# Shared-expert units rescheduled around the routed rounds, and output stores moved to another queue

A Trainium2 kernel in raw Bass, reviewed for correctness before it was run.

## The reference

~~~python
import numpy as np
import jax
import jax.numpy as jnp
def _softmax(x, axis=-1):
    return jax.nn.softmax(x, axis=axis)
def _gelu(x):
    return jax.nn.gelu(x, approximate=True)
def _silu(x):
    return jax.nn.silu(x)
def _sigmoid(x):
    return jax.nn.sigmoid(x)
def _layernorm(x, axis=-1, eps=1e-05):
    m = jnp.mean(x, axis=axis, keepdims=True)
    v = jnp.var(x, axis=axis, keepdims=True)
    return (x - m) / jnp.sqrt(v + eps)
def _scatter_add(tgt, idx, src, axis=0):
    return tgt.at[idx].add(src)
def _segment_sum(src, seg, n):
    return jax.ops.segment_sum(src, seg, n)
kernel_name = 'mk_seq_postln_d1_jaxref_r8_12b81b'
def setup_inputs(seed: int=0):
    np.random.seed(seed)
    _w = jnp.asarray
    def _L0_attn_setup():
        import jax, jax.numpy as jnp
        import numpy as np
        _J6 = jnp.array([[0, 0, 0, 0, 0, 1], [0, 0, 0, 0, -1, 0], [0, 0, 0, 1, 0, 0], [0, 0, 1, 0, 0, 0], [0, -1, 0, 0, 0, 0], [1, 0, 0, 0, 0, 0]], dtype=jnp.float32)
        _PAIRS = [(0, 1), (0, 2), (0, 3), (1, 2), (1, 3), (2, 3)]
        _H = 16
        _SCALE = 6.0 ** (-0.5)
        def _plucker_lines(p1, p2):
            parts = [p1[..., i] * p2[..., j] - p1[..., j] * p2[..., i] for i, j in _PAIRS]
            lines = jnp.stack(parts, axis=-1)
            n = jnp.linalg.norm(lines, axis=-1, keepdims=True)
            return lines / jnp.maximum(n, 1e-12)
        key = jax.random.key(seed)
        ks = jax.random.split(key, 9)
        B, T, D, H = (2, 256, 128, _H)
        std = 0.02
        return {'x': jax.random.normal(ks[0], (B, T, D), jnp.float32), 'W1_q': jax.random.normal(ks[1], (4 * H, 2 * D), jnp.float32) * std, 'W2_q': jax.random.normal(ks[2], (4 * H, 2 * D), jnp.float32) * std, 'W1_k': jax.random.normal(ks[3], (4 * H, D), jnp.float32) * std, 'W2_k': jax.random.normal(ks[4], (4 * H, D), jnp.float32) * std, 'Wv': jax.random.normal(ks[5], (D, D), jnp.float32) * std, 'bv': jnp.zeros((D,), jnp.float32), 'Wo': jax.random.normal(ks[6], (D, D), jnp.float32) * std, 'bo': jnp.zeros((D,), jnp.float32)}
    _L0_attn_in = _L0_attn_setup()
    def _L0_ffn_setup():
        import jax, jax.numpy as jnp
        import numpy as np
        B, S, H, I, E_ROUTED, TOP_K = (8, 256, 128, 256, 8, 2)
        def _expert(x, Wg, Wu, Wd):
            return jax.nn.silu(x @ Wg.T) * (x @ Wu.T) @ Wd.T
        key = jax.random.key(seed)
        ks = jax.random.split(key, 9)
        s = 0.02
        return {'x': jax.random.normal(ks[0], (B, S, H), dtype=jnp.float32), 'Wg_s': jax.random.normal(ks[1], (I, H), dtype=jnp.float32) * s, 'Wu_s': jax.random.normal(ks[2], (I, H), dtype=jnp.float32) * s, 'Wd_s': jax.random.normal(ks[3], (H, I), dtype=jnp.float32) * s, 'Wg': jax.random.normal(ks[4], (E_ROUTED, I, H), dtype=jnp.float32) * s, 'Wu': jax.random.normal(ks[5], (E_ROUTED, I, H), dtype=jnp.float32) * s, 'Wd': jax.random.normal(ks[6], (E_ROUTED, H, I), dtype=jnp.float32) * s, 'Wr': jax.random.normal(ks[7], (E_ROUTED, H), dtype=jnp.float32) * s, 'rb': jnp.zeros((E_ROUTED,), dtype=jnp.float32)}
    _L0_ffn_in = _L0_ffn_setup()
    _d = {'L0_attn_x': _L0_attn_in['x'], 'L0_attn_W1_q': _L0_attn_in['W1_q'], 'L0_attn_W2_q': _L0_attn_in['W2_q'], 'L0_attn_W1_k': _L0_attn_in['W1_k'], 'L0_attn_W2_k': _L0_attn_in['W2_k'], 'L0_attn_Wv': _L0_attn_in['Wv'], 'L0_attn_bv': _L0_attn_in['bv'], 'L0_attn_Wo': _L0_attn_in['Wo'], 'L0_attn_bo': _L0_attn_in['bo'], 'L0_ffn_Wg_s': _L0_ffn_in['Wg_s'], 'L0_ffn_Wu_s': _L0_ffn_in['Wu_s'], 'L0_ffn_Wd_s': _L0_ffn_in['Wd_s'], 'L0_ffn_Wg': _L0_ffn_in['Wg'], 'L0_ffn_Wu': _L0_ffn_in['Wu'], 'L0_ffn_Wd': _L0_ffn_in['Wd'], 'L0_ffn_Wr': _L0_ffn_in['Wr'], 'L0_ffn_rb': _L0_ffn_in['rb']}
    _x0 = _d['L0_attn_x']
    _d['L0_attn_x'] = jax.random.normal(jax.random.fold_in(jax.random.key(seed), 1), (16, 512, 128), dtype=_x0.dtype)
    del _x0
    return _d
def reference(L0_attn_x, L0_attn_W1_q, L0_attn_W2_q, L0_attn_W1_k, L0_attn_W2_k, L0_attn_Wv, L0_attn_bv, L0_attn_Wo, L0_attn_bo, L0_ffn_Wg_s, L0_ffn_Wu_s, L0_ffn_Wd_s, L0_ffn_Wg, L0_ffn_Wu, L0_ffn_Wd, L0_ffn_Wr, L0_ffn_rb):
    def _L0_attn_ref(x, W1_q, W2_q, W1_k, W2_k, Wv, bv, Wo, bo):
        import jax, jax.numpy as jnp
        import numpy as np
        _J6 = jnp.array([[0, 0, 0, 0, 0, 1], [0, 0, 0, 0, -1, 0], [0, 0, 0, 1, 0, 0], [0, 0, 1, 0, 0, 0], [0, -1, 0, 0, 0, 0], [1, 0, 0, 0, 0, 0]], dtype=jnp.float32)
        _PAIRS = [(0, 1), (0, 2), (0, 3), (1, 2), (1, 3), (2, 3)]
        _H = 16
        _SCALE = 6.0 ** (-0.5)
        def _plucker_lines(p1, p2):
            parts = [p1[..., i] * p2[..., j] - p1[..., j] * p2[..., i] for i, j in _PAIRS]
            lines = jnp.stack(parts, axis=-1)
            n = jnp.linalg.norm(lines, axis=-1, keepdims=True)
            return lines / jnp.maximum(n, 1e-12)
        B, T, D = x.shape
        H = _H
        dh = D // H
        x_prev = jnp.pad(x[:, :-1, :], ((0, 0), (1, 0), (0, 0)))
        bg = jnp.concatenate([x, x_prev], axis=-1)
        q1 = (bg @ W1_q.T).reshape(B, T, H, 4)
        q2 = (bg @ W2_q.T).reshape(B, T, H, 4)
        k1 = (x @ W1_k.T).reshape(B, T, H, 4)
        k2 = (x @ W2_k.T).reshape(B, T, H, 4)
        q = _plucker_lines(q1, q2).transpose(0, 2, 1, 3)
        k = _plucker_lines(k1, k2).transpose(0, 2, 1, 3)
        Jk = k @ _J6.T
        logits = jnp.einsum('bhtc,bhsc->bhts', q, Jk) * _SCALE
        causal = jnp.tril(jnp.ones((T, T), dtype=bool))
        logits = jnp.where(causal[None, None], logits, -jnp.inf)
        attn = jax.nn.softmax(logits, axis=-1)
        v = (x @ Wv.T + bv).reshape(B, T, H, dh).transpose(0, 2, 1, 3)
        o = jnp.einsum('bhts,bhsd->bhtd', attn, v)
        o = o.transpose(0, 2, 1, 3).reshape(B, T, D)
        return o @ Wo.T + bo
    def _L0_ffn_ref(x, Wg_s, Wu_s, Wd_s, Wg, Wu, Wd, Wr, rb):
        import jax, jax.numpy as jnp
        import numpy as np
        B, S, H, I, E_ROUTED, TOP_K = (8, 256, 128, 256, 8, 2)
        def _expert(x, Wg, Wu, Wd):
            return jax.nn.silu(x @ Wg.T) * (x @ Wu.T) @ Wd.T
        shared = _expert(x, Wg_s, Wu_s, Wd_s)
        logits = jnp.einsum('bsh,eh->bse', x, Wr) + rb
        probs = jax.nn.sigmoid(logits)
        scores, idx = jax.lax.top_k(probs, TOP_K)
        cw = (jax.nn.one_hot(idx, E_ROUTED, dtype=x.dtype) * scores[..., None]).sum(-2)
        out = shared
        for e in range(E_ROUTED):
            out = out + cw[..., e:e + 1] * _expert(x, Wg[e], Wu[e], Wd[e])
        return out
    x = L0_attn_x
    x = _layernorm(x + _L0_attn_ref(x, L0_attn_W1_q, L0_attn_W2_q, L0_attn_W1_k, L0_attn_W2_k, L0_attn_Wv, L0_attn_bv, L0_attn_Wo, L0_attn_bo), axis=-1)
    x = _layernorm(x + _L0_ffn_ref(x, L0_ffn_Wg_s, L0_ffn_Wu_s, L0_ffn_Wd_s, L0_ffn_Wg, L0_ffn_Wu, L0_ffn_Wd, L0_ffn_Wr, L0_ffn_rb), axis=-1)
    return x
_drawn_inputs = setup_inputs
def setup_inputs(seed=0):
    import zlib
    import numpy as np
    out = dict(_drawn_inputs(seed))
    spreads = {'L0_attn_bv': (0.0, 0.352), 'L0_attn_bo': (0.0, 0.1), 'L0_ffn_rb': (0.0, 0.8)}
    factors = {'L0_attn_W1_q': 8.0,
     'L0_attn_W2_q': 8.0,
     'L0_attn_W1_k': 8.0,
     'L0_attn_W2_k': 8.0,
     'L0_attn_Wv': 8.0,
     'L0_ffn_Wg_s': 6.799,
     'L0_ffn_Wu_s': 6.698,
     'L0_ffn_Wd_s': 6.644,
     'L0_ffn_Wg': 8.0,
     'L0_ffn_Wu': 8.0,
     'L0_ffn_Wd': 8.0,
     'L0_ffn_Wr': 8.0}
    for name, (base, spread) in spreads.items():
        noise = np.random.default_rng([zlib.crc32(name.encode()), seed]).standard_normal(out[name].shape)
        drawn = base * np.exp(spread * noise) if base else spread * noise
        out[name] = jnp.asarray(drawn.astype(out[name].dtype))
    for name, factor in factors.items():
        out[name] = (out[name] * factor).astype(out[name].dtype)
    return out
~~~

## The kernel before

This version passed the check below.

Parts that the change does not touch are left out, as marked.

~~~python
import concourse.bass as bass
from concourse import mybir
from contextlib import ExitStack
FP32 = mybir.dt.float32
FP16 = mybir.dt.float16
I32 = mybir.dt.int32
ALU = mybir.AluOpType
ACT = mybir.ActivationFunctionType
AX = mybir.AxisListType
P = 128
T = 512
NT = T // P
H = 16
DH = P // H
HP = H // 4
LINE = 6
FEAT = 32
HH = 2 * H
SPLIT_UP = 1024.0
SCALE = 6.0 ** -0.5
NE = 8
FF = 256
EPS = 1e-5
UP = 64.0
H_UP = 8.0
ROOT_SEED = 1596983876.0
ROOT_FIRST = 2.8
ROOT_GAIN = 1.8020301831312877
ROOT_SCALE = -0.375 / ROOT_GAIN ** 5
ROW = P + 2
UNIT = 2 * P
CHUNK = 1024
NCHUNK = 5
PIECES = {
# ... lines 35 to 40 left out
BANK_MATE = {(2, 2): (0, 2), (3, 2): (1, 2)}
SQUARES = {
# ... lines 43 to 48 left out
def spread(ap, dim, n):
    shape = list(ap.shape)
    shape[dim] = n
    return ap.broadcast_to(shape)
def block_program(nc, x, bo, rb, w_attention, w_experts, out):
    NB = x.shape[0]
    ctx = ExitStack()
    with ctx:
        def sb(name, shape, dt=FP32):
            return ctx.enter_context(nc.sbuf_tensor(name, shape, dt))
        def pb(name, shape, dt=FP32):
            return ctx.enter_context(nc.psum_tensor(name, shape, dt))
        def sem(name):
            return ctx.enter_context(nc.semaphore(name))
# ... lines 63 to 68 left out
        NX = NE + 1
        w_T = sb("w_T", [P, NX + 1, 2, 6, P], FP16)
        def w_raw(e):
            return w_T[:, e + 1].rearrange("p w k n -> p (w k n)").bitcast(FP32)
        xrow = sb("xrow", [P, 2, NT, 2, ROW])
        slot_i = sb("slot_i", [P, 2, 2, NT], I32)
# ... lines 75 to 85 left out
        stats = sb("stats", [P, NT, 6])
        meanvar = sb("meanvar", [P, NT, 2])
        vareps = sb("vareps", [P, NT])
        rstd = sb("rstd", [P, NT])
        x1 = sb("x1", [P, 2, NT, P])
        x1T = sb("x1T", [P, 2, 2, T], FP16)
        wr_T = sb("wr_T", [P, 2, NE], FP16)
        rb_bc = sb("rb_bc", [P, NE])
        rb4 = sb("rb4", [P, NT, NE])
        iota_i = sb("iota_i", [P, NT, NE], I32)
        iota_e = sb("iota_e", [P, NT, NE])
        tri = sb("tri", [P, P], FP16)
        ones16 = sb("ones16", [P, P], FP16)
        picks = sb("picks", [P, NT, NE], FP16)
        rt = {n: sb("rt_" + n, [P, NT, NE]) for n in ("logit", "prob", "eq", "cand", "rest", "slot")}
        one = sb("one", [P, 2, NT, NE])
        oneslot = sb("oneslot", [P, 2, NT, NE])
        rmax = sb("rmax", [P, 2, NT])
        rmin = sb("rmin", [P, NT])
        slot_f = sb("slot_f", [P, 2, NT])
        place_i = sb("place_i", [P, 2, NT], I32)
        EARLY = 20
        SLOTS = 8
        MID_SLOT = EARLY // 2 % (SLOTS // 2)
        xT_sh = sb("xT_sh", [P, SLOTS // 2, 2, T], FP16)
        x1_in = sb("x1_in", [P, SLOTS // 2, NT, P])
        NRT = 2 * NB * T // UNIT + NE
        unit_f = sb("unit_f", [P, NRT])
        unit_first = sb("unit_first", [P, NRT])
        unit_i = sb("unit_i", [P, 2, NRT], I32)
        base8 = sb("base8", [P, NE])
        upto8 = sb("upto8", [P, NE, NE])
        powers = sb("powers", [P, 6])
        def sb_a(name, shape, dt=FP32):
            return attention.enter_context(nc.sbuf_tensor(name, shape, dt))
        x_in = sb_a("x_in", [P, 2, NT, P])
        xT = sb_a("xT", [P, T + 1])
        p12 = sb_a("p12", [P, 2, 2, NT, H, 4])
        prodA = sb_a("prodA", [P, NT * HH, LINE])
        prodB = sb_a("prodB", [P, NT * HH, LINE])
        nrm = sb_a("nrm", [P, NT * HH])
        rs_c = sb_a("rs_c", [P, NT * HH])
        rs_a = sb_a("rs_a", [P, NT * HH])
        rs_b = sb_a("rs_b", [P, NT * HH])
        w_allT = sb_a("w_allT", [P, 4 * P])
        w_prevT = w_allT[:, 3 * P:4 * P]
# ... lines 132 to 137 left out
        NTOK = NB * T
        CAP = NTOK + UNIT
        TAIL = NE * CAP
        x1_dram = nc.dram_tensor("x1_scratch", (NB, T, P), FP32).ap()
        x1T_dram = nc.dram_tensor("x1T_scratch", (NB, P, 2, T), FP16).ap()
        rows_dram = nc.dram_tensor("rows_scratch", (TAIL + UNIT, ROW), FP32).ap()
        z_dram = nc.dram_tensor("z_scratch", (2 * NTOK, P), FP32).ap()
        S = [pb(f"S{i}", [P, CHUNK]) for i in range(2)]
        O = [pb(f"O{i}", [P, T]) for i in range(2)]
        W0 = pb("W0", [P, T])
        W1 = pb("W1", [P, T])
        W = [W0, W1]
# ... lines 150 to 173 left out
        NMASK = sum(len(v) for v in SQUARES.values())
        NPROD = 6
        CONSTS = 11 + NE
        CONSTS2 = 9 + NE
        PEEL = 4
        def over_batches(eng, body):
            body(0, 0, True, False)
            for b in range(1, PEEL):
                body(b, b % 2, False, False)
            with eng.Fori(PEEL // 2, NB // 2 - 1) as i:
                body(2 * i, 0, False, False)
                body(2 * i + 1, 1, False, False)
# ... lines 186 to 197 left out
        def dispatch(pool, c, par, tiles, choices=(0, 1)):
# ... lines 199 to 201 left out
            for t in tiles:
                for k in choices:
                    pool.indirect_dma_start(
                        out=rows_dram, in_=xrow[:, par, t, k, :], in_offset=None,
                        out_offset=bass.IndirectOffsetOnAxis(ap=slot_i[:, par, k, t:t + 1], axis=0),
                        bounds_check=TAIL - 1, oob_is_err=False).then_inc(rows_out[par], 16)
        def products(dst, many, one):
# ... lines 209 to 215 left out
        NSH = NTOK // UNIT
        ROUND = 14
        NRING = 12
        TURN = NRING // 2
        MIDS = ROUND - NRING
        ROUNDS = NRT // NRING
        ZRING = 4
        phase2 = ctx.enter_context(ExitStack())
        def sb2(name, shape, dt=FP32):
            return phase2.enter_context(nc.sbuf_tensor(name, shape, dt))
# ... lines 226 to 229 left out
        acc = sb2("acc", [P, NTOK // P, P])
        rows = sb2("rows", [P, NRING, 2, ROW])
        y = sb2("y", [P, NRING, 2, P])
        sch = {n: sb2("sch_" + n, [P, NE]) for n in ("count", "units", "end", "gap")}
        sch_i = sb2("sch_i", [P, NE], I32)
        sch_sum = sb2("sch_sum", [P, NE, NE])
        slot_end = sb2("slot_end", [P, NE], I32)
        past = sb2("past", [P, 2, NRT, NE])
        unit_expert = sb2("unit_expert", [P, NRT])
        unit_gap = sb2("unit_gap", [P, NRT])
        turn_parts = sb2("turn_parts", [P, NRT // TURN, TURN])
        turn_f = sb2("turn_f", [P, NRT // TURN])
        turn_experts = sb2("turn_experts", [P, NRT // TURN], I32)
        unit_row = sb2("unit_row", [P, NRT], I32)
        z = sb2("z", [P, ZRING, 2, NT, P])
        stats2 = sb2("stats2", [P, 2 * NT, 6])
        meanvar2 = sb2("meanvar2", [P, 2, 2 * NT, 2])
# ... lines 247 to 249 left out
        eps8 = sb2("eps8", [P, 2 * NT])
        res = sb2("res", [P, 2, 2 * NT, P])
        consts2 = sem("consts2"); w_hi = sem("w_hi"); w_lo = sem("w_lo")
        slot_end_done = sem("slot_end_done"); table_done = sem("table_done")
        pads_out = sem("pads_out")
        sh_in = [sem(f"sh_in{r}") for r in range(SLOTS // 2)]
        rt_in = [sem(f"rt_in{r}") for r in range(NRING)]
        xT2_full = sem("xT2_full"); xT2_read = sem("xT2_read")
        gu_full = sem("gu_full"); gate_silu = sem("gate_silu"); hid_done = sem("hid_done"); hi_done = sem("hi_done")
        lo_done = sem("lo_done"); down_full = sem("down_full"); acc_done = sem("acc_done")
        y_ready = sem("y_ready"); z_out = [sem(f"z_out{r}") for r in range(NRING)]
        z_in = [sem(f"z_in{r}") for r in range(ZRING)]; zsum_done = sem("zsum_done"); tot_done = sem("tot_done")
        eps_set = sem("eps_set"); stats2_done = sem("stats2_done"); aggr_done = sem("aggr_done")
        var2_done = sem("var2_done"); rstd2_done = sem("rstd2_done"); shift_done = sem("shift_done")
        res_done = sem("res_done"); res_out = [sem(f"res_out{k}") for k in range(4)]
        stats_step = sem("stats_step")
        SHARED = NE
        def place_in_round(q):
            return q + q // TURN
        def is_shared(p):
            return p % (TURN + 1) == TURN
        def slot_at(p):
            return p // (TURN + 1) if is_shared(p) else p - p // (TURN + 1)
        def number_at(i, p):
            return EARLY + MIDS * i + slot_at(p) if is_shared(p) else NRING * i + slot_at(p)
        def unit_at(i, p):
            return EARLY + ROUND * i + p
        def back(i, p, n):
            return (i, p - n) if p >= n else (i - 1, p - n + ROUND)
        def early_at(i, p):
            return isinstance(i, int) and i < 0
        def over_rounds(eng, routed, shared):
            def round_of(i):
                for p in range(ROUND):
                    (shared if is_shared(p) else routed)(i, p)
            round_of(0)
            with eng.Fori(1, ROUNDS - 1) as i:
                round_of(i)
            round_of(ROUNDS - 1)
        assert NSH == EARLY + MIDS * ROUNDS and NRT == NRING * ROUNDS and NRING == 2 * TURN and ROUND == 14
        NPAIR = NB // 2
        def over_pairs(eng, body):
            body(0, 0, 0)
            body(1, 1, 0)
            with eng.Fori(1, NPAIR // 2) as i:
                body(2 * i, 0, i)
                body(2 * i + 1, 1, i)
        assert NB % 4 == 0 and ZRING == 4
        block = ctx.enter_context(nc.Block())
        @block.sync
        def _(sp):
            sp.dma_start(w_allT[:, :], w_attention[:, 0:4 * P]).then_inc(w_in, 16)
            for dst, src in loads:
                sp.dma_start(dst, src).then_inc(wts_in, 16)
            for par in range(2):
                sp.sem_inc(x1_out[par], 16)
                sp.sem_inc(x1T_out[par], 16)
            for e in range(NX):
                sp.dma_start(w_raw(e), w_experts[e]).then_inc(w2_in[e], 16)
            def body(b, par, first, last):
                if routes(b):
                    store_x1(b - 2, par)
                    store_x1T(b - 2, par)
            def store_x1(c, par):
                sp.wait_ge(x1_done, c + 1)
                sp.dma_start(x1_dram[bass.ds(c, 1)].rearrange("a (t p) d -> p (a t) d", p=P), x1[:, par])\
                    .then_inc(x1_out[par], 16)
            def store_x1T(c, par):
                sp.wait_ge(x1T_read, c + 1)
                sp.dma_start(x1T_dram[bass.ds(c, 1)].rearrange("a p s n -> p (a s) n"), x1T[:, par])\
                    .then_inc(x1T_out[par], 16)
            over_batches(sp, body)
            def load_shared(b, slot):
                sp.dma_start(xT_sh[:, slot], x1T_dram[bass.ds(b, 1)].rearrange("a p s n -> p (a s) n"))\
                    .then_inc(sh_in[slot], 16)
                sp.dma_start(x1_in[:, slot], x1_dram[bass.ds(b, 1)].rearrange("o (a p) d -> p (o a) d", p=P))\
                    .then_inc(sh_in[slot], 16)
            def load_early(b):
                sp.wait_ge(x1_out[b % 2], 16 * (b // 2 + 1) + 16)
                sp.wait_ge(x1T_out[b % 2], 16 * (b // 2 + 1) + 16)
                if 2 * b >= SLOTS:
                    sp.wait_ge(acc_done, 2 * b + 2 - SLOTS)
                load_shared(b, b % (SLOTS // 2))
            def store_pads():
                sp.wait_ge(slot_end_done, 1)
                for e in range(NE):
                    at = sp.value_load(slot_end[0:1, e:e + 1], min_val=e * CAP, max_val=e * CAP + NTOK)
                    sp.dma_start(rows_dram[bass.ds(at, UNIT)].rearrange("(a p) w -> p a w", p=P), pad_rows[:, :, :])\
                        .then_inc(pads_out, 16)
            def shared(i, p):
                if slot_at(p) == 0:
                    first = isinstance(i, int) and i == 0
                    sp.wait_ge(acc_done, 2 * (EARLY // 2 - SLOTS // 2) + 2 if first else number_at(i, p))
                    load_shared(EARLY // 2 + i, MID_SLOT)
            def routed(i, p):
                q, n = slot_at(p), number_at(i, p)
                if not (isinstance(i, int) and i == 0):
                    sp.wait_ge(z_out[q], 2 * 16 * i)
                at = sp.value_load(unit_row[0:1, bass.ds(n, 1)], min_val=0, max_val=TAIL)
                sp.dma_start(rows[:, q], rows_dram[bass.ds(at, UNIT)].rearrange("(a p) w -> p a w", p=P))\
                    .then_inc(rt_in[q], 16)
            for b in range(4):
                load_early(b)
            store_x1(NB - 2, 0)
            store_x1T(NB - 2, 0)
            load_early(4)
            store_x1(NB - 1, 1)
            store_x1T(NB - 1, 1)
            load_early(5)
            load_early(6)
            store_pads()
            for b in range(7, EARLY // 2):
                load_early(b)
            for par in range(2):
                sp.wait_ge(x1T_out[par], 16 * NB // 2 + 16)
                sp.wait_ge(x1_out[par], 16 * NB // 2 + 16)
                sp.wait_ge(rows_out[par], 2 * NT * 16 * NB // 2 + 16)
            sp.wait_ge(pads_out, 16 * NE)
            sp.wait_ge(table_done, 1)
            over_rounds(sp, routed, shared)
            for q in range(NRING):
                sp.wait_ge(z_out[q], 2 * 16 * ROUNDS)
            def load_z(b, r):
                for k in range(2):
                    sp.dma_start(z[:, r, k], z_dram[bass.ds(b * T + k * NTOK, T)].rearrange("(t p) d -> p t d", p=P))\
                        .then_inc(z_in[r], 16)
            for b in range(ZRING):
                load_z(b, b)
            def refill(b, r):
                sp.wait_ge(tot_done, b + 1)
                load_z(b + ZRING, r)
            with sp.Fori(0, NB // ZRING - 1) as i:
                for r in range(ZRING):
                    refill(ZRING * i + r, r)
            for k in range(4):
                sp.wait_ge(res_out[k], 16 * NB // 4)
        @block.gpsimd
        def _(pool):
            steps = [0]
            def then_wait(ins):
                steps[0] += 1
                ins.then_inc(pool_step, 1)
                pool.wait_ge(pool_step, steps[0])
            pool.memset(ident[:, :], 0.0).then_inc(pool_step, 1)
            pool.memset(ident16[:, :], 0.0).then_inc(pool_step, 1)
            pool.wait_ge(pool_step, 2)
            for m in (ident, ident16):
                pool.affine_select(out=m[:, :], in_=m[:, :], compare_op=ALU.not_equal, fill=1.0, base=0,
                                   pattern=[[-1, P]], channel_multiplier=1).then_inc(consts, 1)
            pool.memset(minus_half[:, :], -0.5).then_inc(consts, 1)
            pool.memset(xT[:, 0:1], 0.0).then_inc(consts, 1)
            pool.memset(feat[:, :, :], 0.0).then_inc(consts, 1)
            pool.memset(v_aug[:, :, :, :, :], 0.0).then_inc(pool_step, 1)
            pool.wait_ge(pool_step, 3)
            for par in range(2):
                pool.memset(v_aug[:, par, :, :, DH:DH + 1].rearrange("p t h o -> p (t h) o"), 1.0)\
# ... lines 406 to 438 left out
            for k, step in enumerate((1, UNIT)):
                pool.iota(unit_i[:, k, :], pattern=[[step, NRT]], base=0, channel_multiplier=0).then_inc(pool_step, 1)
            pool.memset(upto8[:, :, :], 1.0).then_inc(pool_step, 1)
            steps[0] = 6
# ... lines 443 to 445 left out
            pool.affine_select(out=upto8[:, :, :], in_=upto8[:, :, :], compare_op=ALU.is_ge, fill=0.0, base=0,
                               pattern=[[1, NE], [-1, NE]], channel_multiplier=0).then_inc(consts2, 1)
            for r in range(TURN):
                pool.memset(powers[:, r:r + 1], float(NE ** r)).then_inc(consts2, 1)
            for e in range(NE):
# ... lines 451 to 506 left out
            def inv_std_pair(p, r):
                pool.wait_ge(var2_done, p + 1)
                if not (isinstance(p, int) and p < 2):
                    pool.wait_ge(res_done, 2 * (p - 1))
                pool.tensor_tensor(rstd2[:, r, :], vareps2[:, r, :], minus_half[:, :], ALU.pow).then_inc(rstd2_done, 1)
            def pair(p, r, i):
# ... lines 513 to 520 left out
        def _(pe):
# ... lines 522 to 561 left out
            MATES = len(BANK_MATE)
            SECOND = next(iter(BANK_MATE))
# ... lines 564 to 744 left out
            over_batches(pe, body)
            def gate_up(u, r, xT, e):
                if not (isinstance(u, int) and u < 2):
                    pe.wait_ge(hid_done, u - 1)
# ... lines 749 to 753 left out
            def weights(e, w, k):
                if isinstance(e, int):
                    return w_T[:, 0, w, k, :]
                return w_T[:, 1:NX, w, k, :][:, bass.ds(e, 1), :].rearrange("p o n -> p (o n)")
            def down(u, r, e):
                pe.wait_ge(lo_done, u + 1)
                par = r % 2
# ... lines 761 to 783 left out
            def wait_emptied(i, p):
                if early_at(i, p):
                    pe.wait_ge(acc_done, unit_at(i, p) + 1)
                elif is_shared(p):
                    pe.wait_ge(acc_done, number_at(i, p) + 1)
                else:
                    pe.wait_ge(y_ready, number_at(i, p) + 1)
            def down_at(i, p):
                wait_emptied(*back(i, p, 2))
                if early_at(i, p) or is_shared(p):
                    e = SHARED
                else:
                    e = expert_of(turn["before" if p % (TURN + 1) == TURN - 1 else "now"], slot_at(p) % TURN)
                down(unit_at(i, p), p, e)
            def columns_of(slot, half):
                return xT_sh[:, slot, :, half * UNIT:(half + 1) * UNIT]
            def gate_up_early(m):
                pe.wait_ge(sh_in[m // 2 % (SLOTS // 2)], 32 * (m // SLOTS + 1))
                if m < 2:
                    pe.wait_ge(s_exp, NCHUNK * HP * NB - 1 + m)
                gate_up(m, m, columns_of(m // 2 % (SLOTS // 2), m % 2), SHARED)
            def down_early(m):
                if m < 2:
                    pe.wait_ge(o_read, HP * NB - 1 + m)
                else:
                    pe.wait_ge(acc_done, m - 1)
                down(m, m, SHARED)
            def early(m):
                gate_up_early(m)
                down_early(m - 2)
            def routed(i, p):
                q, n, u = slot_at(p), number_at(i, p), unit_at(i, p)
                if not (isinstance(n, int) and n == NRT - 1):
                    transposes(n + 1, (q + 1) % NRING, i if q + 1 < NRING else i + 1)
                if p % (TURN + 1) == 0:
                    t = 2 * i + p // (TURN + 1)
                    if not (isinstance(t, int) and t == 0):
                        turn["before"] = experts_of(t - 1)
                    turn["now"] = experts_of(t)
                pe.wait_ge(xT2_read, n + 1)
                gate_up(u, p, xT_rt[:, q % 2], expert_of(turn["now"], q % TURN))
                down_at(*back(i, p, 2))
            def shared(i, p):
                j = slot_at(p)
                pe.wait_ge(sh_in[MID_SLOT], 32 * (i + 1 + EARLY // SLOTS))
                gate_up(unit_at(i, p), p, columns_of(MID_SLOT, j), SHARED)
                down_at(*back(i, p, 2))
            turn = {}
            pe.wait_ge(w_lo, NX)
# ... lines 833 to 837 left out
            gate_up_early(1)
            for t in range(NT):
                transpose_out(NB - 1, t, False)
            pe.wait_ge(outT_read, NT * NB - 1)
            ranks(NB - 2)
            transpose_o(NB - 1)
            early(2)
            project_out(NB - 1)
            for m in (3, 4, 5):
                early(m)
            transpose_x1(NB - 1, 1, NB - 1, NB - 1, True)
            early(6)
            router(NB - 1, 1)
            early(7)
            ranks(NB - 1)
            for m in range(8, EARLY):
                early(m)
            pe.wait_ge(table_done, 1)
            transposes(0, 0, 0)
            over_rounds(pe, routed, shared)
            turn["before"] = turn["now"]
            for p in (ROUND - 2, ROUND - 1):
                down_at(ROUNDS - 1, p)
        @block.scalar
        def _(act):
            def copy_points(c, half):
                act.wait_ge(pts_full, 2 * c + half + 1)
                if half == 0:
                    act.wait_ge(prodB_done, NPROD * c)
                    act.wait_ge(prodB_read, c)
                act.copy(p12[:, :, :, 2 * half:2 * half + 2].rearrange("p a s t h c -> p (a s) t (h c)"),
                         W[(half + 1) % 2][:, :].rearrange("p (t a n) -> p a t n", t=2, a=4)).then_inc(pts_read, 1)
            def copy_values(c, par):
                act.wait_ge(val_full, c + 1)
                act.copy(v_aug[:, par, :, :, 0:DH].rearrange("p t h d -> p (t h) d"),
                         W0[:, :].rearrange("p (n d) -> p n d", d=DH)).then_inc(val_read, 1)
            def exps(b, g, chunks):
                for c in chunks:
                    n = HP * b + g
                    act.wait_ge(s_full, NCHUNK * n + c + 1)
                    if c == 0 and not (isinstance(n, int) and n < 2):
                        act.wait_ge(pv_done, n - 1)
                    act.activation(probs[:, g % 2, c, :], S[(g + c) % 2][:, :], ACT.Exp,
                                   scale=-SCALE / SPLIT_UP ** 2).then_inc(s_exp, 1)
# ... lines 882 to 896 left out
            def load_x(c, par):
                act.wait_ge(xres_done, c - 1) if not (isinstance(c, int) and c < 2) else None
                act.dma_start(x_in[:, par], x[bass.ds(c, 1)].rearrange("a (t p) d -> p (a t) d", p=P))\
                    .then_inc(xin_in[par], 16)
            load_x(0, 0)
# ... lines 902 to 949 left out
            copy_x1T(NB - 2, 0)
            def send(i, p):
                q = slot_at(p)
                act.wait_ge(down_full, unit_at(i, p) + 1)
                act.wait_ge(rt_in[q], 16 * (i + 1))
                for a in range(2):
                    ins = act.activation(y[:, q, a, :], O[p % 2][:, a * P:(a + 1) * P], ACT.Copy,
                                         scale=rows[:, q, a, P:P + 1])
                ins.then_inc(y_ready, 1)
            def gate(u, r):
                act.wait_ge(gu_full, u + 1)
                if not (isinstance(u, int) and u < 2):
# ... lines 962 to 964 left out
            def early(m):
                gate(m, m)
                if m >= 1:
                    high_half(m - 1, m - 1)
            def unit(i, p):
                gate(unit_at(i, p), p)
                high_half(unit_at(i, p) - 1, p - 1)
                i3, p3 = back(i, p, 3)
                if not early_at(i3, p3) and not is_shared(p3):
                    send(i3, p3)
            def high_half(u, r):
                act.wait_ge(hid_done, u + 1)
                if not (isinstance(u, int) and u < 2):
                    act.wait_ge(down_full, u - 1)
                act.copy(hid16[:, r % 2, 0, :], hid[:, r % 2, :]).then_inc(hi_done, 1)
            tanh_logits(NB - 2)
            early(0)
            copy_out(NB - 1, 3)
            early(1)
            copy_oT(NB - 1)
            for m in range(2, 6):
                early(m)
            copy_x1T(NB - 1, 1)
            early(6)
            tanh_logits(NB - 1)
            for m in range(7, EARLY):
                early(m)
            over_rounds(act, unit, unit)
            high_half(unit_at(ROUNDS - 1, ROUND - 1), ROUND - 1)
            for p in range(ROUND - 3, ROUND - 1):
                send(ROUNDS - 1, p)
            def pair(p, r, i):
                act.wait_ge(shift_done, p + 1)
                for h in range(2):
                    b = 2 * p + h
                    if not (isinstance(p, int) and p < 2):
                        act.wait_ge(res_out[2 * r + h], 16 * i)
                    for t in range(NT):
                        src = acc[:, bass.ds(NT * b + t, 1), :].rearrange("p o d -> p (o d)")
                        c = NT * h + t
                        ins = act.activation(res[:, r, c, :], src, ACT.Identity, scale=rstd2[:, r, c:c + 1],
                                             bias=shift2[:, r, c:c + 1])
                    ins.then_inc(res_done, 1)
                    act.wait_ge(res_done, b + 1)
                    act.dma_start(out[bass.ds(b, 1)].rearrange("a (t p) d -> p (a t) d", p=P), res[:, r, NT * h:NT * (h + 1)])\
                        .then_inc(res_out[2 * r + h], 16)
            over_pairs(act, pair)
        @block.vector
        def _(dve):
            base, count = [0], [0]
            def chain(ins):
                ins.then_inc(dve_step, 1)
                count[0] += 1
                dve.wait_ge(dve_step, base[0] + count[0])
            dve.wait_ge(w_in, 16)
            both = w_allT[:, 0:2 * P].rearrange("p (j s h c) -> p j s h c", j=2, s=2, c=4)
            for cols in (both[:, :, 0, :, 1], both[:, :, 1, :, 0],
                         w_prevT.rearrange("p (s h c) -> p s h c", s=2, c=4)[:, :, :, 1]):
                dve.tensor_scalar(cols, cols, -1.0, None, ALU.mult).then_inc(signs_done, 1)
            def spread_bias():
                dve.wait_ge(wts_in, 16 * len(loads))
                dve.tensor_copy(bv_cols[:, :], spread(bv_col, 1, P)).then_inc(bv_spread, 1)
            def small_constants():
                dve.wait_ge(consts, CONSTS)
                dve.tensor_scalar(wr_T[:, 0, :], wr_cols, UP, None, ALU.mult).then_inc(rank_read, 1)
                dve.tensor_copy(iota_e[:, :, :], iota_i[:, :, :])
                dve.tensor_copy(rb4[:, :, :], spread(rb_bc[:, :].rearrange("p (o e) -> p o e", o=1), 1, NT))
# ... lines 1032 to 1267 left out
            def place_units():
# ... lines 1269 to 1272 left out
                chain(dve.scalar_tensor_tensor(out=turn_parts[:, :, :],
                                               in0=unit_expert[:, :].rearrange("p (i r) -> p i r", r=TURN),
                                               scalar=float(NE - 1),
                                               in1=spread(powers[:, :].rearrange("p (o r) -> p o r", o=1), 1, NRT // TURN),
                                               op0=ALU.min, op1=ALU.mult))
                chain(dve.tensor_reduce(turn_f[:, :], turn_parts[:, :, :], AX.X, ALU.add))
                dve.tensor_copy(turn_experts[:, :], turn_f[:, :]).then_inc(table_done, 1)
            def copy_xT(n, q, i):
                dve.wait_ge(xT2_full, n + 1)
                if not (isinstance(n, int) and n < 2):
                    i2, q2 = (i, q - 2) if q >= 2 else (i - 1, q - 2 + NRING)
                    dve.wait_ge(gu_full, unit_at(i2, place_in_round(q2)) + 1)
                dve.tensor_copy(xT_rt[:, q % 2].rearrange("p s m -> p (s m)"), W[q % 2][:, 0:UNIT].bitcast(FP16))\
                    .then_inc(xT2_read, 1)
            def add_shared(u, m, r, slot, half):
                dve.wait_ge(down_full, u + 1)
                dst = acc[:, bass.ds(2 * m, 2), :] if not isinstance(m, int) else acc[:, 2 * m:2 * m + 2, :]
                dve.scalar_tensor_tensor(out=dst.rearrange("p a d -> p (a d)"), in0=O[r % 2][:, 0:UNIT],
                                         scalar=1.0 / (UP * H_UP), in1=x1_in[:, slot, 2 * half:2 * half + 2].rearrange("p a d -> p (a d)"),
                                         op0=ALU.mult, op1=ALU.add).then_inc(acc_done, 1)
            def add_at(i, p):
                if early_at(i, p):
                    m = unit_at(i, p)
                    add_shared(m, m, m, m // 2 % (SLOTS // 2), m % 2)
                elif is_shared(p):
                    add_shared(unit_at(i, p), number_at(i, p), p, MID_SLOT, slot_at(p))
            def hidden(u, par):
                dve.wait_ge(gate_silu, u + 1)
                dve.scalar_tensor_tensor(out=hid[:, par, :], in0=silu[:, par, :], scalar=H_UP / UP ** 2,
                                         in1=S[par][:, 2 * UNIT:4 * UNIT], op0=ALU.mult, op1=ALU.mult)\
                    .then_inc(hid_done, 1)
            def early(m):
                if m >= 3:
                    add_shared(m - 3, m - 3, m - 3, (m - 3) // 2 % (SLOTS // 2), (m - 3) % 2)
                if m >= 1:
                    low_half(m - 1, 1 - m % 2)
                hidden(m, m % 2)
            def unit(i, p):
                u = unit_at(i, p)
                if not is_shared(p):
                    q, n = slot_at(p), number_at(i, p)
                    if not (isinstance(n, int) and n == NRT - 1):
                        copy_xT(n + 1, (q + 1) % NRING, i if q + 1 < NRING else i + 1)
                add_at(*back(i, p, 3))
                low_half(u - 1, 1 - p % 2)
                hidden(u, p % 2)
            def low_half(u, par):
                dve.wait_ge(hi_done, u + 1)
                dve.tensor_tensor(hid16[:, par, 1, :], hid[:, par, :], hid16[:, par, 0, :], ALU.subtract)\
# ... lines 1322 to 1326 left out
            early(1)
            early(2)
            residual(NB - 1, 1)
            variance(NB - 1)
            early(3)
            norm_out(NB - 1, 1)
            split(NB - 1, 1)
            for m in (4, 5, 6):
                early(m)
            read_logits(NB - 1)
            choose(NB - 1, 1)
            slots(NB - 1, 1)
            number_units()
            early(7)
            compare_units()
            early(8)
            place_units()
            for m in range(9, EARLY):
                early(m)
            copy_xT(0, 0, 0)
            over_rounds(dve, unit, unit)
            low_half(unit_at(ROUNDS - 1, ROUND - 1), (ROUND - 1) % 2)
            add_at(ROUNDS - 1, ROUND - 1)
            def add_routed(b, slot):
                dve.wait_ge(zsum_done, b + 1)
                batch = acc[:, bass.ds(NT * b, NT), :]
                dve.tensor_tensor(batch, batch, z[:, slot, 0], ALU.add).then_inc(tot_done, 1)
            def statistics(b, h):
                dve.wait_ge(tot_done, b + 1)
                dve.sem_inc(parted, 1)
                for t in range(NT):
                    src = acc[:, bass.ds(NT * b + t, 1), :].rearrange("p o d -> p (o d)")
                    ins = dve.bn_stats(stats2[:, NT * h + t, :], src)
                ins.then_inc(stats2_done, 1)
            def aggregate(b, r, h):
                dve.wait_ge(stats2_done, b + 1)
                dve.sem_inc(parted, 1)
                for t in range(NT * h, NT * (h + 1)):
                    ins = dve.bn_aggr(meanvar2[:, r, t, :], stats2[:, t, :])
                ins.then_inc(aggr_done, 1)
            def shift_pair(p, r):
                dve.wait_ge(rstd2_done, p + 1)
                dve.scalar_tensor_tensor(out=shift2[:, r, :], in0=meanvar2[:, r, :, 0], scalar=-1.0, in1=rstd2[:, r, :],
                                         op0=ALU.mult, op1=ALU.mult).then_inc(shift_done, 1)
            def pair(p, r, i):
# ... lines 1372 to 1384 left out
_INS = ["L0_attn_x", "L0_attn_bo", "L0_ffn_rb"]
def attention_columns(np, W1_q, W2_q, W1_k, W2_k, Wv, Wo, Wr, bv):
# ... lines 1387 to 1389 left out
    parts += [Wv.T, W1_q[:, P:2 * P].T, W2_q[:, P:2 * P].T, Wo.T, Wr.T, bv.reshape(P, 1)]
    return np.concatenate(parts, axis=1)
def contraction_first(np, gate, up, down):
    parts = [w.T.reshape(P, 2, P) for w in (gate, up)] + [down.T.reshape(2, P, P).transpose(1, 0, 2)]
    return np.concatenate(parts, axis=1).reshape(P, 6 * P)
def kernel(**inputs):
    import numpy as np
    import concourse.bacc as bacc
    from concourse.bass_utils import run_bass_kernel_spmd
    nc = bacc.Bacc("TRN2", target_bir_lowering=False, num_devices=1)
    arrays, args = {}, []
    for name in _INS:
        a = np.ascontiguousarray(inputs[name])
        arrays[f"in_{name}"] = a
        args.append(nc.dram_tensor(f"in_{name}", a.shape, mybir.dt.from_np(a.dtype), kind="ExternalInput").ap())
    names = ["L0_attn_" + n for n in ("W1_q", "W2_q", "W1_k", "W2_k", "Wv", "Wo")] + ["L0_ffn_Wr", "L0_attn_bv"]
    arrays["in_w_attention"] = np.ascontiguousarray(attention_columns(np, *(np.asarray(inputs[n]) for n in names)))
    args.append(nc.dram_tensor("in_w_attention", arrays["in_w_attention"].shape, FP32, kind="ExternalInput").ap())
# ... lines 1408 to 1410 left out
    args.append(nc.dram_tensor("in_w_experts", arrays["in_w_experts"].shape, FP32, kind="ExternalInput").ap())
    shape = inputs["L0_attn_x"].shape
    out = nc.dram_tensor("out_0", shape, FP32, kind="ExternalOutput").ap()
    block_program(nc, *args, out)
    return run_bass_kernel_spmd(nc, [arrays], core_ids=[0]).results[0]["out_0"]
~~~

## The change

Two of the 32 shared-expert units leave the early stretch and run after the last routed round, so that the matmul and activation engines have work while the last routed rows are sent and scattered. `EARLY` falls from 20 to 18, `LATE` is 2, and the last batch is loaded into a free slot (`LATE_SLOT`) for those two units. The final output stores move from the scalar engine to the sync queue, interleaved with the refills of the `z` ring, so that the scalar engine no longer waits on its own results before issuing a DMA.

~~~diff
--- before.py
+++ after.py
@@ -103,11 +103,13 @@
         rmax = sb("rmax", [P, 2, NT])
         rmin = sb("rmin", [P, NT])
         slot_f = sb("slot_f", [P, 2, NT])
         place_i = sb("place_i", [P, 2, NT], I32)
-        EARLY = 20
+        EARLY = 18
+        LATE = 2
         SLOTS = 8
         MID_SLOT = EARLY // 2 % (SLOTS // 2)
+        LATE_SLOT = (EARLY // 2 + 1) % (SLOTS // 2)
         xT_sh = sb("xT_sh", [P, SLOTS // 2, 2, T], FP16)
         x1_in = sb("x1_in", [P, SLOTS // 2, NT, P])
         NRT = 2 * NB * T // UNIT + NE
         unit_f = sb("unit_f", [P, NRT])
@@ -273,8 +275,10 @@
         def number_at(i, p):
             return EARLY + MIDS * i + slot_at(p) if is_shared(p) else NRING * i + slot_at(p)
         def unit_at(i, p):
             return EARLY + ROUND * i + p
+        def late_at(j):
+            return EARLY + ROUND * ROUNDS + j
         def back(i, p, n):
             return (i, p - n) if p >= n else (i - 1, p - n + ROUND)
         def early_at(i, p):
             return isinstance(i, int) and i < 0
@@ -285,9 +289,9 @@
             round_of(0)
             with eng.Fori(1, ROUNDS - 1) as i:
                 round_of(i)
             round_of(ROUNDS - 1)
-        assert NSH == EARLY + MIDS * ROUNDS and NRT == NRING * ROUNDS and NRING == 2 * TURN and ROUND == 14
+        assert NSH == EARLY + MIDS * ROUNDS + LATE and NRT == NRING * ROUNDS and NRING == 2 * TURN and ROUND == 14
         NPAIR = NB // 2
         def over_pairs(eng, body):
             body(0, 0, 0)
             body(1, 1, 0)
@@ -366,8 +370,10 @@
                 sp.wait_ge(rows_out[par], 2 * NT * 16 * NB // 2 + 16)
             sp.wait_ge(pads_out, 16 * NE)
             sp.wait_ge(table_done, 1)
             over_rounds(sp, routed, shared)
+            sp.wait_ge(acc_done, EARLY)
+            load_shared(NB - 1, LATE_SLOT)
             for q in range(NRING):
                 sp.wait_ge(z_out[q], 2 * 16 * ROUNDS)
             def load_z(b, r):
                 for k in range(2):
@@ -377,11 +383,20 @@
                 load_z(b, b)
             def refill(b, r):
                 sp.wait_ge(tot_done, b + 1)
                 load_z(b + ZRING, r)
-            with sp.Fori(0, NB // ZRING - 1) as i:
+            def store(b, r):
+                sp.wait_ge(res_done, b + 1)
+                sp.dma_start(out[bass.ds(b, 1)].rearrange("a (t p) d -> p (a t) d", p=P), res[:, r // 2, NT * (r % 2):NT * (r % 2 + 1)])\
+                    .then_inc(res_out[r], 16)
+            for r in range(ZRING):
+                refill(r, r)
+            with sp.Fori(1, NB // ZRING - 1) as i:
                 for r in range(ZRING):
                     refill(ZRING * i + r, r)
+                    store(ZRING * (i - 1) + r, r)
+            for b in range(NB - 2 * ZRING, NB):
+                store(b, b % ZRING)
             for k in range(4):
                 sp.wait_ge(res_out[k], 16 * NB // 4)
         @block.gpsimd
         def _(pool):
@@ -855,10 +870,15 @@
             pe.wait_ge(table_done, 1)
             transposes(0, 0, 0)
             over_rounds(pe, routed, shared)
             turn["before"] = turn["now"]
-            for p in (ROUND - 2, ROUND - 1):
-                down_at(ROUNDS - 1, p)
+            pe.wait_ge(sh_in[LATE_SLOT], 32 * (1 + len(range(LATE_SLOT, EARLY // 2, SLOTS // 2))))
+            for j in range(LATE):
+                gate_up(late_at(j), j, columns_of(LATE_SLOT, j), SHARED)
+                down_at(ROUNDS - 1, ROUND - 2 + j)
+            for j in range(LATE):
+                wait_emptied(ROUNDS - 1, ROUND - 2 + j)
+                down(late_at(j), j, SHARED)
         @block.scalar
         def _(act):
             def copy_points(c, half):
                 act.wait_ge(pts_full, 2 * c + half + 1)
@@ -989,11 +1009,13 @@
             tanh_logits(NB - 1)
             for m in range(7, EARLY):
                 early(m)
             over_rounds(act, unit, unit)
-            high_half(unit_at(ROUNDS - 1, ROUND - 1), ROUND - 1)
-            for p in range(ROUND - 3, ROUND - 1):
-                send(ROUNDS - 1, p)
+            for j in range(LATE):
+                gate(late_at(j), j)
+                high_half(late_at(j) - 1, 1 - j)
+                send(ROUNDS - 1, ROUND - 3 + j)
+            high_half(late_at(LATE - 1), LATE - 1)
             def pair(p, r, i):
                 act.wait_ge(shift_done, p + 1)
                 for h in range(2):
                     b = 2 * p + h
@@ -1004,11 +1026,8 @@
                         c = NT * h + t
                         ins = act.activation(res[:, r, c, :], src, ACT.Identity, scale=rstd2[:, r, c:c + 1],
                                              bias=shift2[:, r, c:c + 1])
                     ins.then_inc(res_done, 1)
-                    act.wait_ge(res_done, b + 1)
-                    act.dma_start(out[bass.ds(b, 1)].rearrange("a (t p) d -> p (a t) d", p=P), res[:, r, NT * h:NT * (h + 1)])\
-                        .then_inc(res_out[2 * r + h], 16)
             over_pairs(act, pair)
         @block.vector
         def _(dve):
             base, count = [0], [0]
@@ -1344,10 +1363,15 @@
             for m in range(9, EARLY):
                 early(m)
             copy_xT(0, 0, 0)
             over_rounds(dve, unit, unit)
-            low_half(unit_at(ROUNDS - 1, ROUND - 1), (ROUND - 1) % 2)
+            for j in range(LATE):
+                low_half(late_at(j) - 1, 1 - j)
+                hidden(late_at(j), j)
             add_at(ROUNDS - 1, ROUND - 1)
+            low_half(late_at(LATE - 1), LATE - 1)
+            for j in range(LATE):
+                add_shared(late_at(j), EARLY + MIDS * ROUNDS + j, j, LATE_SLOT, j)
             def add_routed(b, slot):
                 dve.wait_ge(zsum_done, b + 1)
                 batch = acc[:, bass.ds(NT * b, NT), :]
                 dve.tensor_tensor(batch, batch, z[:, slot, 0], ALU.add).then_inc(tot_done, 1)
~~~

## The check

The check is the build for the chip, then a run in the instruction-level simulator with its race detector on. The run must end, and the outputs must be finite and agree with the reference within bounds. The ways it can end:

A. it passes
B. a data race: two accesses to the same memory (SBUF, PSUM or DRAM) that nothing orders, a PSUM bank conflict among them
C. a semaphore race: a wait that different increments can meet, or an increment or clear that is not ordered with a wait and can change what the wait sees
D. deadlock or hang: instructions wait on each other for ever, whether the build finds the cycle, the simulator stops, or the run times out
E. NaN or inf turns up in an output or on the way
F. wrong values: finite, but they differ from the reference by more than the check allows
G. a read of memory that was never written or still holds another tile's data, or an access out of bounds
H. the build refuses the kernel: no space, an operand or instruction that the hardware rules do not allow, or a check of the builder such as low-precision accumulation
I. the chip stops the program with an error

## The review, before the run

The numbers are NB = 16, NSH = 32, NRT = 72, ROUNDS = 6 and MIDS = 2. 18 + 12 + 2 = 32, so the assert holds. Early units cover batches 0–8, the middle units 9–14 and the late units 15.

**Slots and `sh_in`.**
- `MID_SLOT` = 9 % 4 = 1. Its early loads are batches 1 and 5, so the wait `32 * (i + 1 + EARLY // SLOTS)` = 32(i+3) is exact.
- The first middle load waits for `acc_done` ≥ 2·(9−4)+2 = 12, which is batch 5's units 10 and 11. Later ones wait for 18+2i, which is both units of the previous round.
- `LATE_SLOT` = 2. Its early loads are batches 2 and 6, so `len(range(2, 9, 4))` = 2 and PE waits for 96, the third load.
- The late load overwrites batch 6 (units 12, 13) behind `sp.wait_ge(acc_done, EARLY)`, where 14 would do. `x1_out` and `x1T_out` for batch 15 were waited on before the rounds.
- DVE reads `x1_in` behind `down_full`, which follows PE's `sh_in` wait.

**Hand-over from early units to rounds.** `unit_at(-1, 11..13)` gives 15, 16 and 17. 18 and 14 are even, so unit parity still matches `p % 2`.

**Late units 102 and 103, engine by engine.**
- PE: `gate_up`(102) needs `hid_done` ≥ 101. `down`(100) needs `y_ready` ≥ 70 and `lo_done` ≥ 101. `gate_up`(103) needs `hid_done` ≥ 102. `down`(101) needs `y_ready` ≥ 71 and `lo_done` ≥ 102. Then `down`(102) needs `y_ready` ≥ 72, and `down`(103) needs `acc_done` ≥ 30.
- ACT: gate 102, high 101, send p=11 (`y_ready` 71), gate 103, high 102, send p=12 (72), high 103.
- DVE: low 101, hidden 102, low 102, hidden 103, add 101 (`acc_done` 30), low 103, add 102, add 103.
- Send p=11 needs only `down`(99), already issued. High 102 needs `down`(100), issued before `gate_up`(103). High 103 needs `down`(101). No cycle.
- `O[0]` is rewritten only after send p=12, and `O[1]` only after the add of unit 101. `S[0]` and `S[1]` are rewritten only after hidden 100 and hidden 101. No two engines share a bank unordered.
- `hid`, `hid16` and `silu` keep the order of the loop body, with parities `1 - j` and `j` correct.
- `turn["before"] = turn["now"]` still precedes the down for p=12, whose branch selects "before". The down for p=13 is shared.

**`acc`.** Late numbers are 30 and 31, the tokens of batch 15. `add_routed`(15) comes on DVE after many self-waits on `tot_done`, so the same-engine read after write is ordered.

**Output stores.**
- Refills 0–3 are unrolled. The loop i = 1, 2 refills 4–11 and stores 0–7, and the tail stores 8–15. All 16 loads and 16 stores occur once.
- `res[:, r // 2, NT * (r % 2):...]` with r = b % 4 names the half ACT wrote, and `res_out[r]` equals `res_out[2 * r + h]` on ACT. ACT waits 16·i before rewriting, i being the earlier stores of that slot. The final wait of 64 is met.
- Dropping ACT's own `res_done` wait is safe because SP now waits `res_done` ≥ b+1 before reading. The increment sits on the last of four in-order activations.

**Deadlock in the tail**, the place that deserves the least trust. SP now runs refills and stores in one order. Store(b−4) follows refill(b), which needs `tot_done` ≥ b+1. ACT's batch b already needs the statistics of its own pair, so this holds before ACT waits for that store. In the other direction, the load of batch b+4 sits behind store(b−5). DVE and Pool would have to run more than four pairs ahead to close a cycle, and `meanvar2` and `rstd2` hold two pairs. The bodies of `pair` on Pool and DVE are not shown, so this rests on buffer depth.

**Build.** `ZRING * (i - 1) + r` is the kind of expression `back` and `store_x1(b - 2, ...)` already use. No buffer grows. Numerics are the same arithmetic in a different order of units.

Chances: A 92, B 2, C 1, D 2, E 0.5, F 1, G 0.5, H 1, I 0.
Forecast: A.

## The result

The version passed the check. It also gave the right result on a Trainium2 chip.

## An earlier try

An earlier version of this change deadlocked:

~~~text
DeadlockException: Deadlock detected!
simulate(): machine quiescent with 13 timeline(s) still parked — deadlock:
  core 0 I-11269: parked on SemWait { wait: SyncWait { sync_type: semaphore, id: 189, ant_name: Some("gu_full"), wait_mode: sem_ge_imm, wait_value: Some(103), wait_reg: None }, receive_overhead_ns: 4 }
  core 0 I-13414: parked on SemWait { wait: SyncWait { sync_type: semaphore, id: 192, ant_name: Some("hi_done"), wait_mode: sem_ge_imm, wait_value: Some(102), wait_reg: None }, receive_overhead_ns: 7 }
  core 0 I-13416: parked on DeviceAcquire { device: Engine { engine: DVE, component: WAIT_STAGE }, role: OTHER, parts: DeviceParts { mask: 65535, mode: 0 } }
  core 0 I-13418: parked on DeviceAcquire { device: Engine { engine: DVE, component: WAIT_STAGE }, role: OTHER, parts: DeviceParts { mask: 65535, mode: 0 } }
  core 0 I-13420: parked on DeviceAcquire { device: Engine { engine: DVE, component: WAIT_STAGE }, role: OTHER, parts: DeviceParts { mask: 65535, mode: 0 } }
  core 0 I-13422: parked on DeviceAcquire { device: Engine { engine: DVE, component: WAIT_STAGE }, role: OTHER, parts: DeviceParts { mask: 65535, mode: 0 } }
[cut]
~~~

From that version to this one:

~~~diff
--- before.py
+++ after.py
@@ -102,18 +102,19 @@
         oneslot = sb("oneslot", [P, 2, NT, NE])
         rmax = sb("rmax", [P, 2, NT])
         rmin = sb("rmin", [P, NT])
         slot_f = sb("slot_f", [P, 2, NT])
         place_i = sb("place_i", [P, 2, NT], I32)
         EARLY = 18
         LATE = 2
         SLOTS = 8
         MID_SLOT = EARLY // 2 % (SLOTS // 2)
+        LATE_SLOT = (EARLY // 2 + 1) % (SLOTS // 2)
         xT_sh = sb("xT_sh", [P, SLOTS // 2, 2, T], FP16)
         x1_in = sb("x1_in", [P, SLOTS // 2, NT, P])
         NRT = 2 * NB * T // UNIT + NE
         unit_f = sb("unit_f", [P, NRT])
         unit_first = sb("unit_first", [P, NRT])
         unit_i = sb("unit_i", [P, 2, NRT], I32)
         base8 = sb("base8", [P, NE])
         upto8 = sb("upto8", [P, NE, NE])
         powers = sb("powers", [P, 6])
@@ -364,20 +365,20 @@
             for b in range(7, EARLY // 2):
                 load_early(b)
             for par in range(2):
                 sp.wait_ge(x1T_out[par], 16 * NB // 2 + 16)
                 sp.wait_ge(x1_out[par], 16 * NB // 2 + 16)
                 sp.wait_ge(rows_out[par], 2 * NT * 16 * NB // 2 + 16)
             sp.wait_ge(pads_out, 16 * NE)
             sp.wait_ge(table_done, 1)
             over_rounds(sp, routed, shared)
-            sp.wait_ge(acc_done, EARLY + MIDS * ROUNDS)
-            load_shared(NB - 1, MID_SLOT)
+            sp.wait_ge(acc_done, EARLY)
+            load_shared(NB - 1, LATE_SLOT)
             for q in range(NRING):
                 sp.wait_ge(z_out[q], 2 * 16 * ROUNDS)
             def load_z(b, r):
                 for k in range(2):
                     sp.dma_start(z[:, r, k], z_dram[bass.ds(b * T + k * NTOK, T)].rearrange("(t p) d -> p t d", p=P))\
                         .then_inc(z_in[r], 16)
             for b in range(ZRING):
                 load_z(b, b)
             def refill(b, r):
@@ -864,21 +865,21 @@
             router(NB - 1, 1)
             early(7)
             ranks(NB - 1)
             for m in range(8, EARLY):
                 early(m)
             pe.wait_ge(table_done, 1)
             transposes(0, 0, 0)
             over_rounds(pe, routed, shared)
             turn["before"] = turn["now"]
-            pe.wait_ge(sh_in[MID_SLOT], 32 * (ROUNDS + 1 + EARLY // SLOTS))
+            pe.wait_ge(sh_in[LATE_SLOT], 32 * (1 + len(range(LATE_SLOT, EARLY // 2, SLOTS // 2))))
             for j in range(LATE):
-                gate_up(late_at(j), j, columns_of(MID_SLOT, j), SHARED)
+                gate_up(late_at(j), j, columns_of(LATE_SLOT, j), SHARED)
                 down_at(ROUNDS - 1, ROUND - 2 + j)
             for j in range(LATE):
                 wait_emptied(ROUNDS - 1, ROUND - 2 + j)
                 down(late_at(j), j, SHARED)
         @block.scalar
         def _(act):
             def copy_points(c, half):
                 act.wait_ge(pts_full, 2 * c + half + 1)
                 if half == 0:
@@ -1363,19 +1364,19 @@
                 early(m)
             copy_xT(0, 0, 0)
             over_rounds(dve, unit, unit)
             for j in range(LATE):
                 low_half(late_at(j) - 1, 1 - j)
                 hidden(late_at(j), j)
             add_at(ROUNDS - 1, ROUND - 1)
             low_half(late_at(LATE - 1), LATE - 1)
             for j in range(LATE):
-                add_shared(late_at(j), EARLY + MIDS * ROUNDS + j, j, MID_SLOT, j)
+                add_shared(late_at(j), EARLY + MIDS * ROUNDS + j, j, LATE_SLOT, j)
             def add_routed(b, slot):
                 dve.wait_ge(zsum_done, b + 1)
                 batch = acc[:, bass.ds(NT * b, NT), :]
                 dve.tensor_tensor(batch, batch, z[:, slot, 0], ALU.add).then_inc(tot_done, 1)
             def statistics(b, h):
                 dve.wait_ge(tot_done, b + 1)
                 dve.sem_inc(parted, 1)
                 for t in range(NT):
                     src = acc[:, bass.ds(NT * b + t, 1), :].rearrange("p o d -> p (o d)")
~~~

## Which parts matter

Each of these was run through the same check:

- the change without its part at lines 370 to 370 (from `for q in range(NRING):`) of the kernel before: deadlocked ("DeadlockException: Deadlock detected! / simulate(): machine quiescent with 13 timeline(s) still parked — deadlock: /   core 0 I-11266: parked on SemWait { wait: SyncWait { sync_type: semaphore, id: 189, ant_name: Some("gu_full"), wait_mode: sem_ge_imm, wait_value: Some(103), wait_reg: None }, receive_overhead_ns: 4 }")
- the change without its part at lines 381 to 860 (from `with sp.Fori(0, NB // ZRING - 1) as i:`) of the kernel before: deadlocked ("DeadlockException: Deadlock detected! / simulate(): machine quiescent with 13 timeline(s) still parked — deadlock: /   core 0 I-11150: parked on SemWait { wait: SyncWait { sync_type: semaphore, id: 189, ant_name: Some("gu_full"), wait_mode: sem_ge_imm, wait_value: Some(103), wait_reg: None }, receive_overhead_ns: 4 }")
- the change without its part at lines 1008 to 1350 (from `act.wait_ge(res_done, b + 1)`) of the kernel before: deadlocked ("DeadlockException: Deadlock detected! / simulate(): machine quiescent with 5 timeline(s) still parked — deadlock: /   core 0 I-11282: parked on SemWait { wait: SyncWait { sync_type: semaphore, id: 191, ant_name: Some("hid_done"), wait_mode: sem_ge_imm, wait_value: Some(103), wait_reg: None }, receive_overhead_ns: 4 }")

## Why

The run passed in the simulator and gave the right result on a chip. The earlier try and three runs with a part left out show what the tail of the pipeline depends on.

**The late load must not wait on work behind the late units.** The earlier try had `sp.wait_ge(acc_done, EARLY + MIDS * ROUNDS)`, which is 18 + 12 = 30, and loaded into `MID_SLOT`. The increment that brings `acc_done` to 30 is `add_at(ROUNDS - 1, ROUND - 1)`, the add of unit 18 + 70 + 13 = 101.

On DVE that add stands after the loop holding `low_half(late_at(j) - 1, 1 - j)` and `hidden(late_at(j), j)`.
- DVE stops at the first `low_half`, for unit 101, which needs `hi_done` 102. That is the value in the log.
- On ACT, `high_half` for unit 101 stands after `gate(late_at(0), 0)`, which needs `gu_full` 103, also in the log.
- On PE, `gate_up` for unit 102 stands after the wait on `sh_in[MID_SLOT]`.
- The load that raises that semaphore stands on SP after the wait for `acc_done` 30.

DVE therefore waits for ACT, ACT for PE, PE for SP, and SP for an add further down DVE's own stream.

**Why slot 2 breaks the ring.** `LATE_SLOT` is (9 + 1) % 4 = 2. Batches 2 and 6 use it early, the last of them as units 12 and 13, and no middle round touches it. `sp.wait_ge(acc_done, EARLY)` asks for 18, which the adds in the first round reach. Each add waits on `down_full`, which follows that unit's `gate_up`. The wait therefore covers both PE's last read of `xT_sh` and DVE's last read of `x1_in` in that slot.

**The count PE waits for.** `32 * (1 + len(range(LATE_SLOT, EARLY // 2, SLOTS // 2)))` is 32 · 3 = 96: two early loads plus the late one, at 32 each. A wait of 64 would already be met by batch 6's load, and PE could read old columns (not run).

**The late load is needed and its place matters.** The run without it stops at `gu_full` 103, because slot 2's semaphore ends at 64. The load also stands before `sp.wait_ge(z_out[q], 2 * 16 * ROUNDS)`. That wait needs the last two sends, which stand on ACT after `gate(late_at(0), 0)`, so a load placed after it would close another ring (not run).

**PE, ACT and DVE must all carry the late units.** No run left out ACT's late loop. Without the part that includes PE's late loop, ACT again stops at `gu_full` 103. Without the part that includes DVE's late loop, the first parked wait is `hid_done` 103, which `high_half` for unit 102 asks for and only `hidden(late_at(0), 0)` supplies.

**PSUM reuse at the end.** `wait_emptied(ROUNDS - 1, ROUND - 2 + j)` asks for `y_ready` 72 before `O[0]` is rewritten and `acc_done` 30 before `O[1]` is. The first comes from ACT's second late send. The second comes from the add of unit 101, which stands before the last `low_half` on DVE.

**Output stores.** `sp.wait_ge(res_done, b + 1)` orders ACT's writes before SP's read of `res`. ACT's kept wait `act.wait_ge(res_out[2 * r + h], 16 * i)` orders the store before ACT rewrites that half. Store(b − 4) stands after refill(b), which needs `tot_done` b + 1. ACT's pair needs its shift and thus those totals first, so this wait cannot hang on ACT.

**Not settled.** Each run with a part left out stops inside the late units, before any output store, and two of them mix the store change with the late loops. Only the full pass speaks for the moved stores. The bodies of `pair` on Pool and DVE are left out. No run gives timing, so whether the new order is faster is open.

## On a chip

The result states that this version also gave the right result on a Trainium2 chip, so correctness is not left to the simulator alone here. The Trainium skill's "PSUM — Partial Sum Buffer" says the hardware raises an error and does not arbitrate when two engines meet in one bank and quadrant, so the `O` and `S` hand-overs depend on their semaphores at chip timing too. Nothing shown gives the time on the chip.

## The review in hindsight

The forecast was right. The deciding step was the list of late units by engine with real semaphore values, ending in "No cycle", together with the slot count that gave `LATE_SLOT` two early loads and a wait of 96. The remark that the wait on `acc_done` is 18 "where 14 would do" reads the key line correctly: this wait asks only for work finished long before the tail. The earlier try shows that waiting for 30 at this place deadlocks.

One weakness is where the least trust went. The review named the output stores. The earlier try and all three runs with a part left out stopped at the late units instead. The engine list started at `gate_up`(102) with its `hid_done` need and did not place SP's load in that chain. It did not say that the load must come before SP's wait on `z_out`, nor that it must not depend on the add of unit 101. The claim held, but the edge that had broken before was checked under slots and not under deadlock.

## What to carry to other kernels

When work is added to the tail of a software pipeline, put its load into the dependency walk. List what the load waits for, and check that no engine must pass the new work to produce it. Choosing a buffer whose last reader finished long ago can remove a ring that reusing the most recent buffer creates. When units are added, the epilogue of every engine that handles such units needs its share: here, leaving out the part with SP's, PE's or DVE's share ended in a deadlock each time (ACT's share was not left out in any run).
